# A change to a kernel

A Trainium2 kernel in raw Bass. Each change is traced through the code before it is run; then its result is given, and at the end why.

## The inputs

From the reference program:

~~~python
kernel_name = 'mk_conv_attn_hybrid_d2_conv_nchw256_r4_57004c'
~~~

The reference program's inputs, by name, type and shape:

~~~text
x: float32 [8, 64, 56, 56]
L0_conv_weight: float32 [64, 576]
L1_attn_Wq: float32 [64, 64]
L1_attn_bq: float32 [64]
L1_attn_Wk: float32 [64, 64]
L1_attn_bk: float32 [64]
L1_attn_Wv: float32 [64, 64]
L1_attn_bv: float32 [64]
L1_ffn_gate_w: float32 [64, 16]
L1_ffn_gate_b: float32 [16]
L1_ffn_w1: float32 [16, 64, 128]
L1_ffn_w2: float32 [16, 64, 128]
L1_ffn_w3: float32 [16, 128, 64]
~~~

## The kernel

This version passes the check below. Parts that the changes do not touch are left out, as marked.

~~~python
import concourse.bass as bass
from concourse import mybir
from contextlib import ExitStack
f32 = mybir.dt.float32
f32r = mybir.dt.float32r
i32 = mybir.dt.int32
u32 = mybir.dt.uint32
ALU = mybir.AluOpType
ACT = mybir.ActivationFunctionType
AX = mybir.AxisListType
BATCHES, CHANNELS, SIDE = 8, 64, 56
TOKENS = SIDE * SIDE
ROWS = 8
CHUNK = ROWS * SIDE
CHUNKS = TOKENS // CHUNK
ALL = BATCHES * CHUNKS
TILE = 112
PER = CHUNK // TILE
TILES = TOKENS // TILE
# ... lines 20 to 22 left out
EXPERTS, HIDDEN, TOP = 16, 128, 2
SLOTS = 128
SORTED_MOST = TOP * TOKENS // SLOTS + EXPERTS - 1
SLICE = -(-SORTED_MOST // CHUNKS)
# ... lines 27 to 29 left out
FX_PARTS = ((0, 3), (3, PAIRS))
# ... lines 31 to 33 left out
class Group:
    def __init__(self, image, first, chunks, tile, size):
        self.image, self.first, self.chunks, self.tile, self.size = image, first, chunks, tile, size
        self.end = CHUNKS * image + first + chunks
        self.pairs = -(-most_tiles(chunks) // 2)
        self.slices = [min(size, self.pairs - k) for k in range(0, self.pairs, size)]
        self.part = slice(first * PER, (first + chunks) * PER)
        self.tiles = chunks * PER
        self.routed_at, self.room = self.end, tile + 2 * self.pairs
LONE_PAIRS = 4
GROUPS = [Group(image, 0, CHUNKS, 0, PAIRS) for image in range(BATCHES - 1)]
# ... lines 45 to 48 left out
SLICES_BEFORE = [sum(len(group.slices) for group in GROUPS[:g]) for g in range(len(GROUPS) + 1)]
LONE, DOUBLE = SLICES_BEFORE[BATCHES - 1], SLICES_BEFORE[BATCHES - 2]
SORTED_ROOM = [max(group.tile + 2 * group.pairs for group in GROUPS if group.image % 2 == p) for p in range(2)]
assert SORTED_MOST == most_tiles(CHUNKS)
# ... lines 53 to 56 left out
def fx_loads(e, part):
    return sum(1 for k in range(e + 1) if fx_buffer(k) == fx_buffer(e) and GROUP_SLICES[k][2] > FX_PARTS[part][0])
OCOLS = CHANNELS + 1
GN_EPS, LN_EPS = 1e-5, 1e-5
ONE = 1
ROWS_MOVED = 16 * TOP * PER
assert SLICE % 2 == 0 and TOKENS % CHUNK == 0
# ... lines 64 to 69 left out
LATE = ALL + 5
LATE_CHUNK = ALL - 2 * CHUNKS
TURN = LONE + LAG["experts"]
# ... lines 73 to 75 left out
SCATTERS_LAST = {GROUPS[-2].routed_at + 1: (0, 1), GROUPS[-2].routed_at + 2: (2, 3), ALL: (4, 5, 6)}
LAST = LATE + 2 * CHUNKS - 1
STEPS = [(0, "pre", "normed"), (1, "pre", "conv"), (2, "pre", "convolved"), (3, "pre", "tokens"),
         (4, "post", "attended"), (4, "post", "residual"), (6, "post", "norm2a"), (7, "post", "norm2b"), (8, "post", "apply2"),
         (9, "stats", "stats"), (10, "post", "turned2"), (10, "pre", "norm1a"), (11, "post", "gate"), (11, "pre", "norm1b"),
         (12, "post", "logits"), (13, "stats", "mean"), (13, "stats", "deviation"), (14, "stats", "variance"), (14, "stats", "scale"),
         (14, "pre", "apply1"), (15, "post", "picked"), (16, "pre", "turned"), (16, "post", "compared"), (16, "post", "gate_exp"),
         (17, "post", "gates")]
# ... lines 84 to 95 stand in the diff
KEY_TILES = -(-TOKENS // 128)
COMBINE_AT_LAST, COMBINED_AT_LAST = (KEY_TILES, KEY_TILES + 3), (KEY_TILES + 2, KEY_TILES + 5)
GIVING = TILES - KEY_TILES
OWN = PER - GIVING
# ... lines 100 to 108 stand in the diff
def moved(count, parity):
    return (count + 1 - parity) // 2 * ROWS_MOVED
class Link:
    def __init__(self, engine, sem, start):
        self.engine, self.sem, self.start, self.count = engine, sem, start, 0
# ... lines 114 to 117 left out
class At:
    def __init__(self, u, c):
        self.u, self.c, self.static = u, c, isinstance(c, int)
        self.n = CHUNKS * u + c
        self.attends = 0 <= u < BATCHES
        self.beside = self.n < ALL
# ... lines 124 to 130 stand in the diff
        return min(max(self.n - LAG[stage], 0), SLICES if stage == "experts" else ALL)
    def active(self, stage):
        if stage == "stats":
            return 0 <= self.u + 2 < BATCHES
        return 0 <= self.n - LAG[stage] < (SLICES if stage == "experts" else ALL)
# ... lines 136 to 141 left out
    def combines(self):
        if self.n >= LATE:
            return [(2, ALL - 2 * CHUNKS + self.n - LATE)] if self.n <= LAST else []
# ... lines 145 to 150 left out
        first = 0 if self.n > ALL else 2 - len(chunks)
        return [(first + slot, CHUNKS * image + c) for slot, c in enumerate(chunks)]
    def combine_at(self, place):
        return COMBINE_AT_LAST[place] if self.n == ALL else COMBINE_AT[place]
    def combined_at(self, place):
        return COMBINED_AT_LAST[place] if self.n == ALL else COMBINED_AT[place]
    def steps(self):
        return 2 * KEY_TILES if self.n == ALL else KEY_TILES
    def moves(self):
        out = [("scatter", m, j) for m in self.scatters() for j in range(PER)]
        back = [("gather", k, j) for _, k in At(*divmod(self.n + 1, CHUNKS)).combines() for j in range(PER)]
        return out + back if self.c else back + out
    def stores(self):
# ... lines 164 to 168 left out
        first = self.n if self.n in (ALL, TURN) else self.n - 1
        return [At(*divmod(n, CHUNKS)) for n in range(first, self.n + ends) if ALL <= n < EXPERTS_END]
    def combined_before(self):
        return sum(len(At(*divmod(n, CHUNKS)).combines()) for n in range(self.n))
# ... lines 173 to 181 left out
        return sum(pairs for _, _, pairs in GROUP_SLICES[:self.index("experts")])
# ... lines 183 to 189 left out
def expert_steps(at):
# ... lines 191 to 196 left out
    here = [k for k, (mine, _) in enumerate(pairs) if mine.n == at.n]
# ... lines 198 to 211 left out
def build(nc, x, conv_w, wq, bq, wk, bk, wv, bv, gate_w, gate_b, w1, w2, w3, out):
# ... lines 213 to 216 left out
    kept = scratch("kept", (ALL, TILE, PER * CHANNELS))
# ... lines 218 to 220 left out
    with ctx:
        def sb(name, shape, dt=f32):
            return ctx.enter_context(nc.sbuf_tensor(name, shape, dt))
        def pb(name, shape, dt=f32):
            return ctx.enter_context(nc.psum_tensor(name, shape, dt))
        ident = sb("ident", [128, 128])
        pair_mean = sb("pair_mean", [128, 128])
        before = sb("before", [TILE, TILE])
# ... lines 229 to 234 left out
        not_first = {n: sb(f"not_first{n}", [TILE, EXPERTS * n]) for n in sorted({group.tiles for group in GROUPS})}
# ... lines 236 to 244 left out
        w12 = [sb(f"w12_{part}", [128, EXPERTS, 2 * HIDDEN], f32r) for part in ("hi", "lo")]
# ... lines 246 to 248 left out
        x_st = sb("x_st", [128, CHUNK // 2])
# ... lines 250 to 254 left out
        x_now = sb("x_now", [128, 2, CHUNK // 2])
        xg = sb("xg", [128, ROWS + 1, PAD])
        x_conv = sb("x_conv", [128, CHUNK // 2])
# ... lines 258 to 260 left out
        ln_c = sb("ln_c", [TILE, PER, CHANNELS])
        ln2_c = sb("ln2_c", [TILE, PER, CHANNELS])
        ln_q = sb("ln_q", [TILE, PER, CHANNELS])
        xn = sb("xn", [TILE, PER, 2, CHANNELS], f32r)
        k_a = [sb(f"k_a{p}", [128, KEY_TILES * 128], f32r) for p in range(2)]
# ... lines 266 to 275 stand in the diff
        xn2 = sb("xn2", [TILE, TILES, 2, CHANNELS], f32r)
        xn2T = sb("xn2T", [128, CHUNK])
        logit = sb("logit", [TILE, PER, EXPERTS])
        top8 = sb("top8", [TILE, PER, 8])
        top8_i = sb("top8_i", [TILE, PER, 8], u32)
        top_f = sb("top_f", [TILE, PER, TOP])
        pick1 = sb("pick1", [TILE, EXPERTS, TILES])
        pick2 = sb("pick2", [TILE, EXPERTS, TILES])
        gates = sb("gates", [TILE, 4, 2, TILES])
        gate_d = sb("gate_d", [TILE, PER])
        gate_e = sb("gate_e", [TILE, PER])
        picks = sb("picks", [TILE, EXPERTS, TILES])
        in_tile = sb("in_tile", [TILE, EXPERTS, TILES])
        upto = sb("upto", [TILE, EXPERTS, TILES])
# ... lines 290 to 298 left out
        slot_f = sb("slot_f", [TILE, TOP, TILES])
        slot = sb("slot", [TILE, 4, TOP, TILES], u32)
        fx = sb("fx", [SLOTS, SLICE, 2, CHANNELS])
        fx_of = [fx[:], k_a[0][:, 0:SLICE * 2 * CHANNELS].bitcast(f32).rearrange("p (t a c) -> p t a c", a=2, c=CHANNELS)]
# ... lines 303 to 310 left out
        first_image = [spare[c // 4][:, c % 4 * (CHUNK // 2):(c % 4 + 1) * (CHUNK // 2)] for c in range(CHUNKS)]
# ... lines 312 to 314 left out
        out_s = sb("out_s", [CHANNELS, CHUNK])
        ps_s = [pb(f"ps_s{i}", [128, 512]) for i in range(2)]
        ps_m = [pb(f"ps_m{i}", [128, 512]) for i in range(2)]
        ps_o = pb("ps_o", [128, 512])
        ps_x = pb("ps_x", [128, 512])
        ps_y = pb("ps_y", [128, 512])
# ... lines 321 to 335 left out
        block = ctx.enter_context(nc.Block())
        def cols(c):
            return bass.ds(c * CHUNK, CHUNK)
        def tiles(c):
# ... lines 340 to 359 left out
        def _(sp):
# ... lines 361 to 375 left out
            def load_halo(b, c, count):
                if count >= 2:
                    wait_apart(sp, s["xconv_ready"], ONE + count - 1)
                for half in range(2):
                    rows = halo(At(b - 1, c), half)
                    first = c * ROWS - 1 + half + rows.start
# ... lines 382 to 387 left out
            def load_slice(at, part):
# ... lines 389 to 391 left out
                first, last = FX_PARTS[part]
# ... lines 393 to 399 left out
                if e > DOUBLE:
                    wait_apart(sp, s["s_done"], ONE + (BATCHES - 1) * CHUNKS * KEY_TILES)
# ... lines 402 to 405 left out
                sp.dma_start(fx_of[fx_buffer(e)][:, 2 * first:2 * last, :, :],
                             sorted_x[b % 2][bass.ds((nxt.slice_tile() + 2 * first) * SLOTS, 2 * (last - first) * SLOTS)]
                             .rearrange("(t p) (a c) -> p t a c", p=SLOTS, a=2))\
                    .then_inc(s[("fx_a_in", "fx_b_in", "fx2_a_in", "fx2_b_in")[2 * fx_buffer(e) + part]], 16)
# ... lines 410 to 416 left out
            def load_expert_weights(pair):
                wait_apart(sp, s["w12_ready"], ONE + pair)
                for half in range(2):
                    for m, w in enumerate((w1, w2)):
                        sp.dma_start((th, up)[m][64 * half:64 * half + 64],
                                     w[bass.ds(pair * 2, 2)].rearrange("e c h -> c e h")).then_inc(s["w12_in"], 16)
# ... lines 423 to 427 left out
            def store_experts(at):
                for mine in at.stores():
                    e, b, many = mine.index("experts"), mine.batch("experts"), 2 * mine.pair_count()
# ... lines 431 to 434 left out
                    sp.dma_start(sorted_y[b % 2][bass.ds(mine.slice_tile() * SLOTS, many * SLOTS)]
                                 .rearrange("(t p) c -> p t c", p=SLOTS), fy[e % 2][:, 0:many, :]).then_inc(s[f"fy_out{e % 2}"], 16)
# ... lines 437 to 439 left out
            def body(at, following=None):
                if at.active("stats"):
                    load_stats(at)
                for _, k in at.combines():
# ... lines 444 to 447 left out
                    sp.dma_start(tc[k % 2][:].rearrange("p a c -> p (a c)"),
                                 kept[bass.ds(k, 1)].rearrange("a p c -> (a p) c")).then_inc(s[f"tc_in{k % 2}"], 16)
# ... lines 450 to 495 left out
            sp.wait_ge(s["stored"], ONE + 16 * ALL)
        @block.gpsimd
        def _(pool):
# ... lines 499 to 546 left out
            def zero(p, c):
                many = min(SLICE, SORTED_ROOM[p] - c * SLICE)
# ... lines 549 to 568 left out
            def gather(k, j):
# ... lines 570 to 573 left out
                for m in range(TOP):
                    g.indirect_dma_start(
                        out=got[k % 2][m][:, j, :], out_offset=None, in_=sorted_y[b % 2][0:GROUPS[group_of(k)].room * SLOTS],
                        in_offset=bass.IndirectOffsetOnAxis(ap=slot[:, b % 4, m, tile:tile + 1], axis=0)).then_inc(s[f"gathered{k % 2}"], 16)
# ... lines 578 to 592 left out
            def body(at):
# ... lines 594 to 601 left out
                for place, (kind, chunk, j) in enumerate(at.moves()):
                    if later and place == later and at.active("pre"):
                        norm1(at)
                    if place % row == 0 and at.attends:
                        wait_apart(pool, s["s_done"], ONE + at.n * KEY_TILES + ROWS_AT[place // row])
# ... lines 607 to 621 left out
        def _(act):
# ... lines 623 to 643 left out
            def turned(at):
                n = at.index("pre")
                act.wait_ge(s["xt_done"], ONE + n + 1)
                for first, last, to in keys_of(at.batch("pre") % 2, at.c):
                    done = a.activation(to, ps_y[:, first:last].rearrange("p (t k) -> p t k", k=to.shape[2]), ACT.Copy)
                done.then_inc(s["k_ready"], 1)
            def turned2(at):
# ... lines 651 to 653 left out
                a.activation(xn2T[:], ps_y[:, 0:CHUNK], ACT.Copy).then_inc(s["r_t_ready"], 1)
# ... lines 655 to 659 left out
            def combined(k):
                act.wait_ge(s["c_t_done"], ONE + k + 1)
                act.wait_ge(s["stored"], ONE + k * 16)
                a.activation(out_s[:], ps_y[0:CHANNELS, 0:CHUNK], ACT.Copy).then_inc(s["out_ready"], 1)
                if k >= LATE_CHUNK:
                    wait_apart(act, s["out_ready"], ONE + k + 1)
                    act.dma_start(out_v[k // CHUNKS, :, cols(k % CHUNKS)], out_s[:]).then_inc(s["stored"], 16)
                    if k + 2 < ALL:
                        wait_apart(act, s["c_ready"], ONE + k + 1)
                        act.dma_start(tc[k % 2][:].rearrange("p a c -> p (a c)"),
                                      kept[bass.ds(k + 2, 1)].rearrange("a p c -> (a p) c")).then_inc(s[f"tc_in{k % 2}"], 16)
            def expert(at, name, pair):
                f = at.pairs_before() + pair
                if name == "fx":
                    act.wait_ge(s["fx_t_done"], ONE + f + 1)
                    act.wait_ge(s["h_done"], ONE + f)
                    a.activation(fxT[:], ps_z[:, 0:2 * SLOTS], ACT.Copy).then_inc(s["fxT_ready"], 1)
                elif name == "hidden":
                    act.wait_ge(s["h_done"], ONE + f + 1)
                    act.wait_ge(s["hid_ready"], ONE + f)
                    a.activation(th[:], (ps_x if at.beside else ps_s[f % 2])[:].rearrange("p (t m h) -> p t m h", t=2, m=2)[:, :, 0, :],
                                 ACT.Tanh, scale=0.5).then_inc(s["th_ready"], 1)
                elif name == "turn":
                    act.wait_ge(s["ht_done"], ONE + f + 1)
                    act.wait_ge(s["y_done"], ONE + f)
                    a.activation(hidT[:], (ps_x if at.beside else ps_m[0])[:, 0:2 * SLOTS], ACT.Copy).then_inc(s["ht_ready"], 1)
                elif name == "down":
                    act.wait_ge(s["y_done"], ONE + f + 1)
                    if pair == 0:
                        act.wait_ge(s[f"fy_out{at.index('experts') % 2}"], ONE + at.index("experts") // 2 * 16)
                    a.activation(fy[at.index("experts") % 2][:, 2 * pair:2 * pair + 2, :],
                                 (ps_z if at.beside else ps_m[1])[:, 0:2 * CHANNELS].rearrange("p (t c) -> p t c", c=CHANNELS),
                                 ACT.Copy, scale=0.5).then_inc(s["fy_ready"], 1)
            events = {"normed": normed, "tokens": tokens, "turned": turned,
# ... lines 694 to 704 stand in the diff
                for i in range(at.steps()):
                    if at.attends:
                        act.wait_ge(s["s_done"], ONE + at.n * KEY_TILES + (i + 1))
                        a.activation(prob[(at.n * KEY_TILES + i) % PROBS][:], ps_s[(at.n * KEY_TILES + i) % 2][:, 0:CHUNK], ACT.Exp).then_inc(s["p_ready"], 1)
                    if i == Z_AFTER and at.active("post"):
                        act.wait_ge(s["pv_done"], ONE + (at.index("post") + 1) * KEY_TILES)
                        act.wait_ge(s["outp_done"], ONE + at.index("post"))
                        a.activation(z_s[:], ps_o[:, 0:CHUNK], ACT.Copy).then_inc(s["z_ready"], 1)
# ... lines 713 to 721 left out
                    if i == at.ask_at and at.asks:
                        next_queries(at.n + 2)
                    if i == SHIFT and at.ahead:
# ... lines 725 to 737 left out
        @block.vector
        def _(dve):
# ... lines 740 to 743 left out
            def expert_weights(pair):
                dve.wait_ge(s["w12_in"], ONE + (pair + 1) * 4 * 16)
                for m, raw in enumerate((th, up)):
                    hi, lo = [part[:, bass.ds(pair * 2, 2), m * HIDDEN:(m + 1) * HIDDEN] for part in w12]
                    v.tensor_copy(hi, raw[:]).then_inc(s["w12_link"], 1)
                    dve.wait_ge(s["w12_link"], ONE + pair * 2 + m + 1)
                    last = v.tensor_tensor(lo, raw[:], hi.bitcast(f32), ALU.subtract)
# ... lines 751 to 761 left out
            def stats(at):
# ... lines 763 to 767 left out
                else:
                    dve.wait_ge(s["x_st_in"], ONE + (n - CHUNKS + 1) * 32)
                    v.bn_stats(gn_stats[:, bass.ds(at.c, 1), :].rearrange("p a b -> p (a b)"), x_st[:]).then_inc(s["stats_done"], 1)
# ... lines 771 to 775 left out
            def deviation(b):
                link = Link(dve, s["gn_link"], b * 4)
                dve.wait_ge(s["gn_mean_done"], ONE + b + 1)
                link(v.tensor_copy(gn_mean[:], ps_y[:, 0:1]))
                link(v.tensor_tensor(gn_d[:], gn_mv[:, 0:1], gn_mean[:], ALU.subtract))
                link(v.tensor_tensor(gn_q[:], gn_d[:], gn_d[:], ALU.mult))
                v.tensor_tensor(gn_e[:], gn_mv[:, 1:2], gn_q[:], ALU.add).then_inc(s["gn_dev_ready"], 1)
            def scale(b):
                link = Link(dve, s["gn_link"], b * 4 + 3)
                dve.wait_ge(s["gn_var_done"], ONE + b + 1)
                v.tensor_scalar(gn_var[:], ps_y[:, 1:2], GN_EPS, None, ALU.add).then_inc(s["gn_var_ready"], 1)
# ... lines 787 to 795 left out
            def conv(at):
# ... lines 797 to 799 left out
                v.tensor_tensor(x_conv[:], ps_z[:, 0:CHUNK // 2], x_now[:, n % 2, :], ALU.add)\
# ... lines 801 to 807 left out
            def apply1(at):
# ... lines 809 to 811 left out
                if at.c < CHUNKS - 1:
                    parts = [(slice(0, PER), v_s[p][0:TILE, tiles(at.c), KEYS])]
                else:
                    parts = [(slice(0, OWN), v_s[p][0:TILE, KEY_TILES - OWN:KEY_TILES, KEYS]),
                             (slice(OWN, PER), v_give[:, :, KEYS])]
                    dve.wait_ge(s["given"], ONE + at.batch("pre") * (TILE // GIVEN) * 16)
                for here, token in parts:
                    last = v.tensor_tensor(token, ln_c[:, here, KEYS], ln_s[:, 3, here].unsqueeze(2)
                                           .to_broadcast([TILE, here.stop - here.start, CHANNELS - 1]), ALU.mult)
                link(last)
                dve.wait_ge(s["xt_done"], ONE + n)
                for here, token in parts:
                    last = v.tensor_copy(xn[:, here, 0, KEYS], token)
                link(last)
                for here, token in parts:
                    last = v.tensor_tensor(xn[:, here, 1, KEYS], token, xn[:, here, 0, KEYS].bitcast(f32), ALU.subtract)
# ... lines 828 to 846 stand in the diff
                dve.wait_ge(s["t_out_dma"], ONE + r * 16)
                o = ps_y[0:TILE, 0:PER * OCOLS].rearrange("p (t c) -> p t c", c=OCOLS)
                v.reciprocal(row_inv[:], o[:, :, CHANNELS]).then_inc(s["o_link"], 1)
                dve.wait_ge(s["o_link"], ONE + r + 1)
# ... lines 851 to 862 left out
            def apply2(at):
# ... lines 864 to 868 left out
                hi, lo = [xn2[:, tiles(at.chunk("post")), part, :] for part in range(2)]
                link(v.tensor_tensor(ln2_c[:], ln2_c[:], ln2_s[:, 3, :].unsqueeze(2).to_broadcast([TILE, PER, CHANNELS]),
                                     ALU.mult))
                link(v.tensor_copy(hi, ln2_c[:]))
                v.tensor_tensor(lo, ln2_c[:], hi.bitcast(f32), ALU.subtract).then_inc(s["r_xn_ready"], 1)
            def logits(at):
# ... lines 875 to 877 left out
                v.tensor_tensor(logit[:], ps_y[0:TILE, 0:PER * EXPERTS].rearrange("p (t e) -> p t e", e=EXPERTS),
                                gate_bb[:].unsqueeze(1).to_broadcast([TILE, PER, EXPERTS]), ALU.add)\
# ... lines 880 to 884 left out
            def picked(at):
# ... lines 886 to 888 left out
                v.tensor_tensor(gate_d[:], top8[:, :, 1], top8[:, :, 0], ALU.subtract).then_inc(s["gate_d_ready"], 1)
                link(last)
            def compared(at):
                here, link = tiles(at.chunk("post")), Link(dve, s["r_link"], at.index("post") * 4 + 2)
                link(v.tensor_copy(top_f[:], top8_i[:, :, 0:TOP]))
                for m, pick in enumerate((pick1, pick2)):
                    last = v.tensor_tensor(pick[:, :, here].rearrange("p e t -> p t e"),
# ... lines 896 to 898 left out
            def gates_of(at):
                r, b, here = at.index("post"), at.batch("post"), tiles(at.chunk("post"))
# ... lines 901 to 907 left out
            def by_expert(b, at):
                tiles = GROUPS[b].tiles
# ... lines 910 to 915 left out
            def route_total(b, link):
                dve.wait_ge(s["total_done"], ONE + b + 1)
                v.tensor_copy(flat_part(b, in_tile), ps_y[0:TILE, 0:EXPERTS * GROUPS[b].tiles]).then_inc(s["total_ready"], 1)
# ... lines 919 to 921 left out
            def route_rank(b, link):
                tiles = GROUPS[b].tiles
# ... lines 924 to 927 left out
                v.tensor_tensor(flat_part(b, upto), flat_part(b, upto), ps_y[0:TILE, 0:EXPERTS * tiles], ALU.add).then_inc(s["rank_ready"], 1)
# ... lines 929 to 938 left out
            def route_slot(b, link, m):
                here = GROUPS[b].part
# ... lines 941 to 974 left out
            def combine(k):
# ... lines 976 to 979 left out
                first, second = got[k % 2]
# ... lines 981 to 986 left out
                v.tensor_tensor(t_out[:, :, 0:CHANNELS], tc[k % 2][:], first[:], ALU.add).then_inc(s["c_ready"], 1)
# ... lines 988 to 992 left out
            def body(at):
                b, coded = at.routes, CODES_AT.get(at.n)
                routes = b is not None
                codes_at = {4: 0, 5: 1, 9: 2, 13: 3, 17: 4} if coded is not None else {}
                done = 0
# ... lines 998 to 1000 left out
                for i in range(at.steps()):
                    if at.ahead:
                        reach = max_reach(at, i)
                        reduces(at.n + 1, range(done, reach))
                        done = reach
# ... lines 1006 to 1018 left out
                    if i == at.ask_at + 1 and at.asks:
                        next_queries(at.n + 2)
                    if i == MAX_TO and at.ahead:
                        max_total(at.n + 1)
                    if routes and i == 17:
                        route_pick(b)
                    if routes and i == 19:
                        route_total(b, link)
                    if routes and i == 20:
                        route_rank(b, link)
                    if routes and i == 21:
                        route_runs(b, link)
                        route_start(b, link)
                    if routes and i == 22:
                        route_slot(b, link, 0)
                    if routes and i == 23:
                        route_slot(b, link, 1)
                    if routes and i == 24:
                        route_slots(b, link)
                assert not routes or link.count == 12, link.count
# ... lines 1039 to 1045 left out
            minus = lambda m, many: raw_a[:, m, 0:1].to_broadcast([CHANNELS, many])
            for twin in range(2):
                v.tensor_tensor(wq_a[:, twin, KEYS], raw_a[:, 0, KEYS], minus(0, CHANNELS - 1), ALU.subtract)
                v.tensor_tensor(wk_a[:, twin, KEYS], raw_a[:, 1, KEYS], minus(1, CHANNELS - 1), ALU.subtract)
                last = v.tensor_tensor(wv_a[:, twin, KEYS], raw_a[:, 2, KEYS], minus(2, CHANNELS - 1), ALU.subtract)
# ... lines 1051 to 1058 left out
            v.tensor_copy(w_out[:, 0:CHANNELS], ps_y[:, 128:128 + CHANNELS])
            v.tensor_scalar(qk_hi[:], ps_y[:, 0:128], 0.125, None, ALU.mult).then_inc(s["qk_hi_ready"], 1)
            dve.wait_ge(s["qk_hi_ready"], ONE + 1)
            v.scalar_tensor_tensor(out=qk_lo[:], in0=ps_y[:, 0:128], scalar=0.125, in1=qk_hi[:].bitcast(f32),
                                   op0=ALU.mult, op1=ALU.subtract).then_inc(s["qk_ready"], 1)
            for place in range(CHUNKS + 1):
# ... lines 1065 to 1084 stand in the diff
            max_total(0)
            iterations(body)
        @block.tensor
        def _(pe):
            t = nc.tensor
            pe.wait_ge(started, 1)
# ... lines 1091 to 1115 stand in the diff
                if i == 0:
                    pe.wait_ge(s["shift_ready"], ONE + at.n + 1)
                    pe.wait_ge(s["q_ready"], ONE + at.n + 1)
# ... lines 1119 to 1129 stand in the diff
                    pe.wait_ge(s["given"], ONE + (u + 1) * (TILE // GIVEN) * 16)
                for i in range(first, KEY_TILES if first == LAST_GROUP else first + GROUP):
                    pe.wait_ge(s["p_ready"], ONE + n * KEY_TILES + (i + 1))
                    side = 64 * (i % 2)
                    t.matmul(ps_o[side:side + CHANNELS, 0:CHUNK], v_s[u % 2][:, i, :], prob[(n * KEY_TILES + i) % PROBS][:],
                             start=(i < 2), stop=(i >= KEY_TILES - 2)).then_inc(s["pv_done"], 1)
            class Bank:
                def __init__(self):
                    self.readers = []
                def take(self, *readers):
                    for name, count in self.readers:
                        wait_apart(pe, s[name], ONE + count)
                    self.readers = list(readers)
            bank_x, bank_y, bank_z, bank_turn, bank_down = Bank(), Bank(), Bank(), Bank(), Bank()
            bank_h = [Bank(), Bank()]
            def conv(at):
# ... lines 1146 to 1149 left out
                for down in range(2):
                    for k in range(KERNEL):
                        for half in range(2):
                            top = down + half * (ROWS // 2)
                            last = t.matmul(ps_z[64 * half:64 * half + 64, 0:CHUNK // 2], wT[:, down, k, :],
# ... lines 1155 to 1157 left out
            def tokens(at):
# ... lines 1159 to 1161 left out
                for j in range(2):
                    last = t.transpose(ps_y[0:TILE, j * 128:(j + 1) * 128], x_conv[:, j * TILE:(j + 1) * TILE], ident[:])
                last.then_inc(s["tt_done"], 1)
            def turned(at):
# ... lines 1166 to 1168 left out
                for j in range(PER):
                    last = t.transpose(ps_y[:, j * TILE:(j + 1) * TILE],
                                       xn[:, j, :, :].bitcast(f32).rearrange("p a b -> p (a b)"),
                                       ident[0:TILE, 0:TILE])
                last.then_inc(s["xt_done"], 1)
            def queries(n, u, c):
                bank_y.take(("q_ready", n + 1))
                pe.wait_ge(s["k_ready"], ONE + n + 1)
                for first, last, keys in keys_of(u % 2, c):
                    t.matmul(ps_y[:, first:last], qk_hi[:], keys, start=True, stop=False)
                    done = t.matmul(ps_y[:, first:last], qk_lo[:], keys, start=False, stop=True)
                done.then_inc(s["q_done"], 1)
# ... lines 1181 to 1208 left out
            def mean(at):
                if at.static and at.c == CHUNKS - 1:
# ... lines 1211 to 1213 left out
                    t.matmul(ps_y[:, 0:1], pair_mean[:], gn_mv[:, 0:1], start=True, stop=True).then_inc(s["gn_mean_done"], 1)
            def variance(at):
                if at.static and at.c == CHUNKS - 1:
                    b = at.u + 2
                    pe.wait_ge(s["gn_dev_ready"], ONE + b + 1)
                    t.matmul(ps_y[:, 1:2], pair_mean[:], gn_e[:], start=True, stop=True).then_inc(s["gn_var_done"], 1)
            def routed(b, weights):
                many = EXPERTS * GROUPS[b].tiles
# ... lines 1222 to 1226 left out
            def route_rank(b):
                bank_y.take(("rank_ready", b + 1))
                routed(b, before).then_inc(s["rank_done"], 1)
            picked = {}
            def expert(at, name, pair):
                f = at.pairs_before() + pair
                if name == "fx":
                    e = at.index("experts")
                    fx_in = (("fx_a_in", "fx_b_in"), ("fx2_a_in", "fx2_b_in"))[fx_buffer(e)]
                    for part in range(2):
                        if pair == FX_PARTS[part][0]:
                            pe.wait_ge(s[fx_in[part]], ONE + fx_loads(e, part) * 16)
# ... lines 1239 to 1242 left out
                    for j in range(2):
                        last = t.transpose(ps_z[:, j * SLOTS:(j + 1) * SLOTS],
                                           fx_of[fx_buffer(e)][:, 2 * pair + j, :, :].rearrange("p a b -> p (a b)"), ident[:])
                    last.then_inc(s["fx_t_done"], 1)
                    for part, (first, last) in enumerate(FX_PARTS):
                        if pair == first:
                            code = pe.value_load(
                                codes[0:1, at.group() % 4, bass.ds(at.chunk("experts"), 1), part:part + 1]
                                .rearrange("p a b -> p (a b)"), min_val=0, max_val=EXPERTS ** (2 * (last - first)) - 1)
                            for j in range(2 * (last - first)):
                                picked[2 * (f - pair + first) + j] = (code >> (j * DIGIT)) & (EXPERTS - 1)
                elif name == "hidden":
                    (bank_x if at.beside else bank_h[f % 2]).take(("hid_ready", f + 1))
                    pe.wait_ge(s["fxT_ready"], ONE + f + 1)
                    for j in range(2):
                        for part in range(2):
                            last = t.matmul((ps_x if at.beside else ps_s[f % 2])[:, j * 2 * HIDDEN:(j + 1) * 2 * HIDDEN], fxT[:, j * SLOTS:(j + 1) * SLOTS],
                                            w12[part][:, bass.ds(picked[2 * f + j], 1), :].rearrange("p a b -> p (a b)"),
                                            start=(part == 0), stop=(part == 1))
                    last.then_inc(s["h_done"], 1)
                elif name == "turn":
                    (bank_x if at.beside else bank_turn).take(("ht_ready", f + 1))
                    pe.wait_ge(s["hid_ready"], ONE + f + 1)
                    for j in range(2):
                        last = t.transpose((ps_x if at.beside else ps_m[0])[:, j * SLOTS:(j + 1) * SLOTS], hid[:, j, :],
                                           ident[:])
                    last.then_inc(s["ht_done"], 1)
                elif name == "down":
                    (bank_z if at.beside else bank_down).take(("fy_ready", f + 1))
                    pe.wait_ge(s["ht_ready"], ONE + f + 1)
                    for j in range(2):
                        last = t.matmul((ps_z if at.beside else ps_m[1])[:, j * CHANNELS:(j + 1) * CHANNELS], hidT[:, j * SLOTS:(j + 1) * SLOTS],
                                        w3s[:, bass.ds(picked[2 * f + j], 1), :].rearrange("p a b -> p (a b)"),
# ... lines 1276 to 1280 left out
            def body(at):
                pre, post = (at.index(n) for n in ("pre", "post"))
                if at.n <= ALL:
                    bank_x.readers = [("ht_ready", at.pairs_before())]
                    bank_z.readers = [("fy_ready", at.pairs_before()), ("xconv_ready", pre)]
                if at.n == ALL:
# ... lines 1287 to 1293 stand in the diff
                     ("gn_var_ready", min(max(at.u + 2, 0), BATCHES))]
                routes = at.routes is not None
                done = 0
                experts = expert_steps(at)
                for i in range(at.steps()):
# ... lines 1299 to 1301 left out
                    if at.ahead:
                        maxima(at.n + 1, at.next_u, range(done, min(done + 1, reach)))
                    first = i - 1 - GROUP
                    if i % GROUP == 1 and first >= 0 and at.attends:
                        weigh(at.n, at.u, first)
                    if i == 1 and at.active("post"):
                        weigh(at.index("post"), at.batch("post"), LAST_GROUP)
                    if at.ahead:
                        maxima(at.n + 1, at.next_u, range(min(done + 1, reach), reach))
                        done = reach
                    if i == at.ask_at and at.asks:
                        queries(at.n + 2, *divmod(at.n + 2, CHUNKS))
# ... lines 1314 to 1322 left out
                    if i == SHIFT and at.ahead:
                        bank_y.take()
                        shift(at.n + 1)
                    if routes and i == 19:
                        route_total(at.routes)
                    if routes and i == 20:
                        route_rank(at.routes)
# ... lines 1330 to 1334 left out
            t.matmul(ps_y[:, 0:128], wq_a[:].rearrange("p a c -> p (a c)"), wk_a[:].rearrange("p a c -> p (a c)"),
                     start=True, stop=True)
            t.transpose(ps_y[:, 128:128 + CHANNELS], wv_a[:].rearrange("p a c -> p (a c)"), ident[0:CHANNELS, 0:CHANNELS])\
                .then_inc(s["qk_prod_done"], 1)
            pe.wait_ge(s["w_twice"], ONE + 1)
            for m in range(6):
                last = t.transpose(ps_x[:, m * CHANNELS:(m + 1) * CHANNELS], twice[:, m * 128:(m + 1) * 128],
                                   ident[0:CHANNELS, 0:CHANNELS])
            last.then_inc(s["wt_done"], 1)
            pe.wait_ge(s["wt_ready"], ONE + 1)
# ... lines 1345 to 1360 stand in the diff
            bank_y.take()
# ... lines 1362 to 1368 stand in the diff
    import numpy as np
    import concourse.bacc as bacc
    from concourse.bass_utils import run_bass_kernel_spmd
    nc = bacc.Bacc("TRN2", target_bir_lowering=False, num_devices=1)
# ... lines 1373 to 1380 left out
~~~

## The check

Each version is built for the chip and then run in the instruction-level simulator with its race detector on. The run must end, and the outputs must be finite and agree with the reference within bounds. A version can fail by a data race, a semaphore race, a deadlock, NaN or inf, wrong values, a read of memory that it has not written, or a refusal by the build. The simulator fills memory that was never written with NaN and refuses most reads of bytes that still belong to an earlier tile.

## Change 1, to the kernel above

~~~diff
--- before.py
+++ after.py
@@ -84,12 +84,14 @@
 EXPERT_STEPS = sorted(
     (3 + 4 * g + at, order, name, g) for g in range(PAIRS) for at, order, name in
     ((0, 1, "fx"), (1, 3, "hidden"), (2, 4, "gated"), (4, 0, "turn"), (5, 2, "down")))
-QUERIES = 3
+QUERIES, QUERIES_LOW = 4, 3
 TOKS = CHUNKS + 2
 KEYS = slice(1, CHANNELS)
-MAXIMA = (1, 2, 2, 2) + 15 * (1,) + (2, 2, 2)
-MAXIMA_ROUTING = (2, 2, 2, 2, 1, 2, 1, 1, 1, 2, 1, 1, 1, 2) + 7 * (1,)
-MAX_TO = 22
+MAXIMA = (1, 2, 2, 2) + 13 * (1,) + (2, 2, 2, 2)
+MAXIMA_FEW = 21 * (1,)
+MAXIMA_ROUTING = (2, 2, 2, 2) + 13 * (1,)
+MAX_TO = 21
+ASK_AT = 7
 GROUP = 4
 Z_AFTER = 2
 PROBS = 7
@@ -100,9 +102,26 @@
 GIVEN = 128 - TILE
 FILLED = GIVING * TILE // GIVEN
 LAST_GROUP = KEY_TILES // GROUP * GROUP - GROUP
-assert sum(MAXIMA) == TILES and sum(MAXIMA_ROUTING) == TILES
 assert 0 < GIVING < PER and FILLED <= KEY_TILES - OWN
-SHIFT = 23
+SHIFT = 22
+WIDE = 128
+FULL = CHUNK // WIDE
+BOTH = FULL * CHUNKS
+def passes(n):
+    return BOTH + CHUNKS * (n % CHUNKS % 2 == 0)
+def passes_before(n):
+    return sum(passes(k) for k in range(n))
+def maximum_of(n, m):
+    if n == 0:
+        return divmod(m, FULL + 1)
+    many = FULL * (CHUNKS - 1)
+    if m < many or passes(n) == BOTH:
+        return m // FULL, m % FULL
+    return (m - many, FULL) if m < many + CHUNKS - 1 else (CHUNKS - 1, m - many - CHUNKS + 1)
+def queries_of(n, j):
+    c = n % CHUNKS
+    first = c % QUERIES * CHUNK + j * WIDE + (CHUNK - FULL * WIDE) * (c % 2)
+    return slice(first, first + (CHUNK - FULL * WIDE if c == CHUNKS - 1 and j == FULL else WIDE))
 def wait_apart(engine, sem, value):
     engine.wait_ge(sem, value)
     engine.nop(nofuse=True)
@@ -124,7 +143,7 @@
         self.ahead = self.attends and not (u == BATCHES - 1 and self.static and c == CHUNKS - 1)
         self.asks = self.attends and self.n + 2 < ALL
         self.routes = next((g for g, group in enumerate(GROUPS) if group.routed_at == self.n), None)
-        self.ask_at = 18 if c and self.routes is None else 17
+        self.ask_at = ASK_AT
         self.next_u = u + 1 if self.static and c == CHUNKS - 1 else u
         self.next_c = 0 if self.static and c == CHUNKS - 1 else c + 1
     def index(self, stage):
@@ -266,10 +285,10 @@
         v_s = [sb(f"v_s{p}", [128, KEY_TILES, CHANNELS]) for p in range(2)]
         v_give = sb("v_give", [TILE, GIVING, CHANNELS])
         q_a = sb("q_a", [128, QUERIES, CHUNK], f32r)
-        q_b = sb("q_b", [128, QUERIES, CHUNK], f32r)
+        q_b = sb("q_b", [128, QUERIES_LOW, CHUNK], f32r)
         prob = [sb(f"prob{i}", [128, CHUNK]) for i in range(PROBS)]
-        max_part = sb("max_part", [TILE, PER, CHUNKS])
-        max_neg = sb("max_neg", [TILE, PER])
+        max_part = sb("max_part", [WIDE, FULL + 1, CHUNKS])
+        max_neg = sb("max_neg", [WIDE, 2 * FULL + 1])
         z_s = sb("z_s", [128, CHUNK])
         row_inv = sb("row_inv", [TILE, PER])
         t_now = sb("t_now", [TILE, PER, CHANNELS])
@@ -694,11 +713,11 @@
                       "turned2": turned2, "gate_exp": gate_exp}
             def next_queries(n):
                 act.wait_ge(s["q_done"], ONE + n + 1)
-                a.activation(q_a[:, bass.ds(n % QUERIES, 1), :].rearrange("p a c -> p (a c)"), ps_y[:, 0:CHUNK], ACT.Copy)\
+                a.activation(q_a[:, n % CHUNKS % QUERIES, :], ps_y[:, 0:CHUNK], ACT.Copy)\
                     .then_inc(s["qa_ready"], 1)
             def next_shift(n):
                 wait_apart(act, s["shiftT_done"], ONE + n + 1)
-                a.activation(q_a[0:1, bass.ds(n % QUERIES, 1), :].rearrange("p a c -> p (a c)"), ps_y[0:1, 0:CHUNK], ACT.Copy)\
+                a.activation(q_a[0:1, n % CHUNKS % QUERIES, :], ps_y[0:1, 0:CHUNK], ACT.Copy)\
                     .then_inc(s["shift_ready"], 1)
             def body(at):
                 experts = expert_steps(at)
@@ -828,19 +847,26 @@
                 last.then_inc(s["xn_ready"], 1)
             def next_queries(n):
                 dve.wait_ge(s["qa_ready"], ONE + n + 1)
-                here = bass.ds(n % QUERIES, 1)
-                flat = lambda ap: ap.rearrange("p a c -> p (a c)")
-                v.tensor_tensor(flat(q_b[:, here, :]), ps_y[:, 0:CHUNK], flat(q_a[:, here, :]).bitcast(f32), ALU.subtract)\
+                v.tensor_tensor(q_b[:, n % QUERIES_LOW, :], ps_y[:, 0:CHUNK], q_a[:, n % CHUNKS % QUERIES, :].bitcast(f32), ALU.subtract)\
                     .then_inc(s["q_ready"], 1)
             def reduces(n, which):
                 for m in which:
-                    dve.wait_ge(s["max_done"], ONE + n * TILES + (m + 1))
-                    v.tensor_reduce(max_part[:, m % PER, m // PER:m // PER + 1],
-                                    ps_m[m % 2][0:TILE, 0:CHUNK], AX.X, ALU.max).then_inc(s["max_red"], 1)
+                    kb, j = maximum_of(n, m)
+                    dve.wait_ge(s["max_done"], ONE + passes_before(n) + (m + 1))
+                    here = queries_of(n, j)
+                    v.tensor_reduce(max_part[0:here.stop - here.start, j, kb:kb + 1],
+                                    ps_m[(passes_before(n) + m) % 2][0:here.stop - here.start, 0:CHUNK], AX.X, ALU.max).then_inc(s["max_red"], 1)
             def max_total(n):
-                dve.wait_ge(s["max_red"], ONE + (n + 1) * TILES)
+                dve.wait_ge(s["max_red"], ONE + passes_before(n + 1))
                 dve.wait_ge(s["shiftT_done"], ONE + n)
-                v.tensor_reduce(max_neg[:], max_part[:], AX.X, ALU.max, negate=True).then_inc(s["maxneg_ready"], 1)
+                if n % CHUNKS % 2:
+                    v.tensor_reduce(max_neg[:, FULL + 1:], max_part[:, 0:FULL, :], AX.X, ALU.max, negate=True).then_inc(s["maxneg_ready"], 1)
+                elif n % CHUNKS < CHUNKS - 1:
+                    v.tensor_reduce(max_neg[:, 0:FULL + 1], max_part[:], AX.X, ALU.max, negate=True).then_inc(s["maxneg_ready"], 1)
+                else:
+                    last = slice(0, CHUNK - FULL * WIDE)
+                    v.tensor_reduce(max_neg[last, FULL:FULL + 1], max_part[last, FULL:FULL + 1, :], AX.X, ALU.max, negate=True)
+                    v.tensor_reduce(max_neg[:, 0:FULL], max_part[:, 0:FULL, :], AX.X, ALU.max, negate=True).then_inc(s["maxneg_ready"], 1)
             def attended(at):
                 r = at.index("post")
                 dve.wait_ge(s["outp_done"], ONE + r + 1)
@@ -1065,20 +1091,20 @@
                 block = range(PER * (place - 2), PER * (place - 1)) if place >= 2 else ()
                 if place < CHUNKS:
                     border(LEADS[place])
-                reduces(0, block[0:1])
                 if place >= 1:
                     norm1a(LEADS[place - 1])
                     norm1b(LEADS[place - 1])
-                reduces(0, block[1:3])
+                reduces(0, block[0:2])
                 if place >= 1:
                     apply1(LEADS[place - 1])
-                reduces(0, block[3:4])
+                reduces(0, block[2:3])
                 if place < CHUNKS:
                     conv(LEADS[place])
                 if place in (1, 2):
                     next_queries(place - 1)
                 if place < CHUNKS:
                     stats(LEADS[place])
+                reduces(0, block[3:4])
             deviation(1)
             scale(1)
             reduces(0, range(TILES - PER, TILES))
@@ -1091,25 +1117,34 @@
             pe.wait_ge(s["consts"], ONE + 1)
             def maxima(n, u, which):
                 for m in which:
+                    before = passes_before(n) + m
+                    kb, j = maximum_of(n, m)
                     if m == 0:
                         pe.wait_ge(s["qa_ready"], ONE + n + 1)
+                    if j == FULL and kb == 0 and n % CHUNKS < CHUNKS - 1:
+                        pe.wait_ge(s["qa_ready"], ONE + n + 2)
                     if m >= 2:
-                        pe.wait_ge(s["max_red"], ONE + n * TILES + (m - 1))
-                    kb, j = m // PER, m % PER
+                        pe.wait_ge(s["max_red"], ONE + before - 1)
                     if m == 0 and n:
                         pe.wait_ge(s["k_ready"], ONE + (u + 1) * CHUNKS - 1)
-                    if m == TILES - PER or n == 0:
+                    if (kb == CHUNKS - 1 and j == 0) or n == 0:
                         pe.wait_ge(s["k_ready"], ONE + u * CHUNKS + kb + 1)
+                    here = queries_of(n, j)
                     for first, last, keys in keys_of(u % 2, kb):
-                        done = t.matmul(ps_m[m % 2][0:TILE, first:last],
-                                        q_a[:, bass.ds(n % QUERIES, 1), j * TILE:(j + 1) * TILE].rearrange("p a c -> p (a c)"),
-                                        keys, start=True, stop=True)
+                        done = t.matmul(ps_m[before % 2][0:here.stop - here.start, first:last],
+                                        q_a[:].rearrange("p a c -> p (a c)")[:, here], keys, start=True, stop=True)
                     done.then_inc(s["max_done"], 1)
             def shift(n):
                 pe.wait_ge(s["maxneg_ready"], ONE + n + 1)
-                for j in range(PER):
-                    last = t.transpose(ps_y[:, j * TILE:(j + 1) * TILE],
-                                       max_neg[:, j:j + 1].to_broadcast([TILE, 128]), ident[0:TILE, 0:TILE])
+                part = CHUNK - FULL * WIDE
+                full = [(j, slice(0, WIDE)) for j in range(FULL)]
+                tiles = [(FULL, slice(WIDE - part, WIDE))] + [(FULL + 1 + j, here) for j, here in full] if n % CHUNKS % 2 \
+                    else full + [(FULL, slice(0, part))]
+                first = 0
+                for j, here in tiles:
+                    many = here.stop - here.start
+                    last = t.transpose(ps_y[:, first:first + many], max_neg[here, j:j + 1].to_broadcast([many, 128]), ident[here, here])
+                    first += many
                 last.then_inc(s["shiftT_done"], 1)
             def scores(at, i):
                 p = at.u % 2
@@ -1119,11 +1154,9 @@
                 t_of = at.n * KEY_TILES + i
                 if t_of >= 2:
                     pe.wait_ge(s["p_ready"], ONE + t_of - 1)
-                keys, now = slice(i * 128, (i + 1) * 128), bass.ds(at.n % QUERIES, 1)
-                t.matmul(ps_s[t_of % 2][:, 0:CHUNK], k_a[p][:, keys], q_a[:, now, :].rearrange("p a c -> p (a c)"),
-                         start=True, stop=False)
-                t.matmul(ps_s[t_of % 2][:, 0:CHUNK], k_a[p][:, keys], q_b[:, now, :].rearrange("p a c -> p (a c)"),
-                         start=False, stop=True).then_inc(s["s_done"], 1)
+                keys, high, low = slice(i * 128, (i + 1) * 128), q_a[:, at.c % QUERIES, :], q_b[:, at.n % QUERIES_LOW, :]
+                t.matmul(ps_s[t_of % 2][:, 0:CHUNK], k_a[p][:, keys], high, start=True, stop=False)
+                t.matmul(ps_s[t_of % 2][:, 0:CHUNK], k_a[p][:, keys], low, start=False, stop=True).then_inc(s["s_done"], 1)
             def weigh(n, u, first):
                 if first == 0:
                     pe.wait_ge(s["z_ready"], ONE + n)
@@ -1287,7 +1320,7 @@
                     for bank in bank_h:
                         bank.readers = [("p_ready", ALL * KEY_TILES)]
                     for bank in (bank_turn, bank_down):
-                        bank.readers = [("max_red", ALL * TILES)]
+                        bank.readers = [("max_red", passes_before(ALL))]
                 bank_y.readers = [] if at.attends and at.c else \
                     [("k_ready", pre), ("logit_used", post), ("out_ready", at.combined_before()),
                      ("rank_ready", sum(group.routed_at < at.n for group in GROUPS)),
@@ -1345,16 +1378,16 @@
             pe.wait_ge(s["qk_ready"], ONE + 1)
             for place in range(CHUNKS + 1):
                 block = range(PER * (place - 2), PER * (place - 1)) if place >= 2 else ()
-                maxima(0, 0, block[0:3])
                 if place < CHUNKS:
                     conv(LEADS[place])
-                maxima(0, 0, block[3:4])
+                maxima(0, 0, block[0:3])
                 if place >= 1:
                     turned(LEADS[place - 1])
                 if place < CHUNKS:
                     tokens(LEADS[place])
                 if place in (1, 2):
                     queries(place - 1, 0, place - 1)
+                maxima(0, 0, block[3:4])
             mean(LEADS[-1])
             variance(LEADS[-1])
             maxima(0, 0, range(TILES - PER, TILES))
@@ -1362,7 +1395,8 @@
             shift(0)
             iterations(body)
 def max_reach(at, i):
-    return sum((MAXIMA if at.c and at.routes is None else MAXIMA_ROUTING)[:i + 1])
+    few = passes(at.n + 1) == BOTH
+    return sum((MAXIMA if not few else MAXIMA_FEW if at.routes is None else MAXIMA_ROUTING)[:i + 1])
 INPUTS = ["x", "L0_conv_weight", "L1_attn_Wq", "L1_attn_bq", "L1_attn_Wk", "L1_attn_bk", "L1_attn_Wv", "L1_attn_bv",
           "L1_ffn_gate_w", "L1_ffn_gate_b", "L1_ffn_w1", "L1_ffn_w2", "L1_ffn_w3"]
 def kernel(**inputs):
~~~

### Trace

1. Hunks in order.
 - Constants: `QUERIES, QUERIES_LOW = 4, 3`, new `MAXIMA`, `MAXIMA_FEW`, `MAXIMA_ROUTING`, `MAX_TO = 21`, `ASK_AT = 7`.
 - `SHIFT = 22`, `WIDE = 128`, `FULL = 3`, `BOTH = 21`, and helpers `passes`, `passes_before`, `maximum_of`, `queries_of`.
 - `ask_at` moves from 17/18 to 7.
 - Buffers: `q_a` has 4 slots, `q_b` 3; `max_part` [128,4,7]; `max_neg` [128,7].
 - ACT `next_queries`/`next_shift`: slot is `n % CHUNKS % QUERIES`.
 - DVE `next_queries`, `reduces`, `max_total`: new indices, counts on `max_done`, `max_red`, and `ps_m` parity.
 - DVE prologue: reduces moved.
 - PE `maxima`, `shift`, `scores`: new operands, new `qa_ready` wait, transposes of 64 or 128 rows into `ps_y`.
 - Tail bank count, PE prologue order, `max_reach`.

2. Do the passes cover all queries? For even c, `queries_of` begins at slot*448 and j=0..3 covers 0..511, so j=3 takes the chunk's last 64 and the next slot's first 64. For odd c the start is slot*448+64 and j=0..2 covers 64..447. Slots for c=0..6 are 0,1,2,3,0,1,2, so an even c below 6 always has its odd partner in the adjacent slot. c=6 gives j=3 the range 1280..1344, 64 wide. Closed.

3. Does `maximum_of` hit each (kb, j) once? Even c, n>0: `many` = 18; m=0..17 give kb 0..5, j 0..2; m=18..23 give j=3, kb 0..5; m=24..27 give kb=6, j 0..3. Odd c: m//3, m%3 gives 21 pairs. n=0: divmod(m,4), 28 pairs. Counts match `passes` of 28 and 21.

4. Schedule sums. `MAXIMA` = 7+13+8 = 28 over 21 entries; `MAXIMA_FEW` = 21 by i=20; `MAXIMA_ROUTING` = 8+13 = 21 by i=16. All end before `MAX_TO` 21. A full group routes at n=7k, where n+1 has c=1, so routing takes 21 as needed. `SCATTERS_LAST` suggests the split group routes at c=4, also followed by an odd chunk; its definition is left out. Even otherwise `not few` selects `MAXIMA`, sum 28, so the count stays right.

5. Does the new wait `qa_ready, ONE + n + 2` hang? In body k, n=k+1 and j=3 starts at m=18. `MAXIMA` cumulates 20 at i=16, 19 at i=15, so m=18 comes at i=15. `queries(k+2)` is asked at i=7 and ACT copies at i=7. It is eight steps earlier on PE. For n=53 chunk 54 is asked since 54 < 56. n with c=6 skips the wait. No hang here.

6. The last key chunk of the next image: its `turned` runs at i=16 of c=6. kb=6 begins at m=24; reach is 24 at i=18 and 26 at i=19. The wait `kb == CHUNKS - 1 and j == 0` therefore sits after that step. m=0 asks only for `(u + 1) * CHUNKS - 1` keys. Closed.

7. Is a `q_a` slot overwritten while used? Body n writes the slot of n+2. c=5 writes slot 0 (last chunk n-1, c=4) while n, n+1 hold 1 and 2. c=6 writes slot 1 (n-1) while 2 and 0 are live. c=0 writes slot 2 (n-1). Other cases reuse n-2. The scores of n-1 precede `queries(n+2)` on PE, the Trainium skill's TensorE page says matmuls start and complete in program order, and ACT waits `q_done`. `q_b` at n%3 likewise overwrites n-1, through `qa_ready`. Closed.

8. Does j=3 see a shifted row 0? `next_shift(n)` writes row 0 of slot n only after all maxima of n, and the read of slot n+1 in maxima(n) precedes shift(n+1). Unshifted in both. Closed.

9. `ps_m` reuse. Parity `before % 2` runs on across chunks of 21. m>=2 waits `max_red` for pass before-2. For m=0 and 1, PE has passed `shift(n-1)`, which waited `maxneg_ready`; DVE raised that after `max_red >= passes_before(n)`. Covered, also for an odd count.

10. Is `max_part`/`max_neg` ever read unwritten? Even c below 6 writes 128 rows in all four columns and reads all. c=6 writes rows 0:64 of column 3 and its total reads just `last` there. Column 3 rows 64..127 then go stale but nobody reads them: c=0 follows and rewrites. Odd c reads `max_part[:, 0:FULL]` and writes `max_neg` columns 4..6; `shift` takes 64 rows from column 3 plus those: 64+384 = 448. Even: 384+64 = 448. `max_total` waits `shiftT_done` of n shifts before overwriting. In the c=6 branch only the second reduce increments; the skill calls the VectorE queue strict FIFO, and the pair is one engine's in-order stream.

11. Are the transposes legal? `max_neg[64:128, 3:4]` with `ident[64:128,64:128]` starts both operands at partition 64, K=64, output 128 partitions by 64 columns. The skill allows row tiles at 32-aligned starts. It warns that different row tiles may not share a bank concurrently; here the 64-row transposes of even chunks start at partition 0 and those of odd chunks at partition 64, but before each `shift` PE waits `maxneg_ready`, which DVE raises only after waiting `shiftT_done` of the earlier shift. No collision is shown. The stationary `q_a` slice is 64 or 128 columns, within 128; the output [128,448] fits one bank.

12. Prologue, place 2. PE: conv(2), m=0..2, turned(1), tokens(2), queries(1), m=3. DVE: norm1(1), reduce 0,1, apply1(1), reduce 2, conv(2), next_queries(1), stats, reduce 3. m=2 needs reduce 0, which precedes apply1; turned(1) needs apply1, which needs only m=0,1; tokens(2) needs DVE conv(2), which follows reduce 2. m=3 needs `qa_ready` 2, produced by queries(1) just before. Place 3: m=5 needs four reduces, the last at the end of place 2; fine. Place 7 handles 20..23, then 24..27 after variance. No cycle. ACT's prologue is left out and unchanged.

13. `ps_y` with the query at i=7. `bank_y.take(("q_ready", n + 1))` makes the next taker wait. DVE subtracts at i=8 after reduces of i=8. A PE `ps_y` event at i=7 issued after `queries` would stall before the i=8 maxima and form a cycle. `STEPS` entry at 7 is `norm2b`, with no PE function of that name printed; the combine places are left out. With shift at 22, `bank_y.take()` leaves no readers, so a `ps_y` write at 23 or 24 would race the ACT copy; route uses on PE are at 19 and 20, before it. `COMBINED_AT` decides and is not printed.

14. Names and space. `before` in `maxima` and `tiles` in `shift` are locals; `routed(b, before)` sits in another function. Growth is 1,792 bytes plus 12; the total cannot be formed. The tail's `passes_before(ALL)` = 1400 matches the number of reduces.

15. No fault follows from the printed lines. The riskiest new access is the j=3 pass reading the next chunk's queries, closed by `pe.wait_ge(s["qa_ready"], ONE + n + 2)` after the ask at i=7. What remains is the unseen combine timing around steps 7 and 23. The forecast is a pass.

Verdict before the run: it passes the check (chance of passing: 76 in 100).

### Result

The version passed the check.

## Why change 1 passed

A near version deadlocked:

~~~text
DeadlockException: Deadlock detected!
simulate(): machine quiescent with 26 timeline(s) still parked — deadlock:
  core 0 I-15233: parked on SemWait { wait: SyncWait { sync_type: semaphore, id: 151, ant_name: Some("max_done"), wait_mode: sem_ge_imm, wait_value: Some(195), wait_reg: None }, receive_overhead_ns: 7 }
  core 0 I-2450: parked on SemWait { wait: SyncWait { sync_type: semaphore, id: 164, ant_name: Some("ln2_link"), wait_mode: sem_ge_imm, wait_value: Some(43), wait_reg: None }, receive_overhead_ns: 8 }
[cut]
~~~

From that version to this one:

~~~diff
--- before.py
+++ after.py
@@ -115,5 +115,8 @@
     if n == 0:
         return divmod(m, FULL + 1)
-    return (m // FULL, m % FULL) if m < BOTH else (m - BOTH, FULL)
+    many = FULL * (CHUNKS - 1)
+    if m < many or passes(n) == BOTH:
+        return m // FULL, m % FULL
+    return (m - many, FULL) if m < many + CHUNKS - 1 else (CHUNKS - 1, m - many - CHUNKS + 1)
 def queries_of(n, j):
     c = n % CHUNKS
~~~

The fragile place is the next image's first chunk, whose maxima run in the body of c=6. That same body runs `turned` at step 16, which makes the image's last key chunk. A pass with `kb == CHUNKS - 1 and j == 0` waits for that chunk's `k_ready` on PE, so it must come later in PE's program than `turned`.

`many = FULL * (CHUNKS - 1)`, which is 18, gives m=18..23 to j=3 over kb 0..5 and puts kb=6 at m=24..27. `MAXIMA` accumulates 24 by i=18 and 26 by i=19, so the wait falls at i=19.

The near version returned `(m // FULL, m % FULL) if m < BOTH`, so m=18 was already kb=6, j=0. `MAXIMA` reaches 19 at i=15, so PE waited there for keys that its own step 16 would start.

The message fits exactly. `passes_before(7)` is 4×28 + 3×21 = 175, and DVE's wait for n=7, m=18 is 1 + 175 + 19 = 195, the parked `max_done` value. The `ln2_link` wait is likely downstream; the cut message does not show PE's own wait.

The deciding rule comes from the code: a wait on one queue cannot precede the instruction on that queue which leads to its increment.

The trace in hindsight. The forecast was right. Step 6 decided it: kb=6 starts at m=24, reached at i=19, after `turned` at i=16.

Step 7 is false in "Other cases reuse `n-2`". That holds for c=2, 3 and 4. At c=1 the slot written is 3, last used by c=3 of the previous image, which is n-5; the reuse is still safe.

Step 13 rested on the unprinted `COMBINED_AT`, and step 4 guessed at the split group from `SCATTERS_LAST`. The pass settles, for the simulator, step 13's doubt about `ps_y` work after step 22 and about the query at step 7. It settles nothing about the chip.

To carry over. When a change reorders passes over key chunks while their producer runs in the same unrolled body, recompute the step at which the first pass on the last chunk waits, and check that it comes after the producer's step on that queue.
